# Reordering of the start-up phase across the Activation, Vector and Tensor queues of a graph-attention kernel

A Trainium2 kernel in raw Bass, reviewed for correctness before it was run.

## The reference

~~~python
import numpy as np
import jax
import jax.numpy as jnp
def _softmax(x, axis=-1):
    return jax.nn.softmax(x, axis=axis)
def _gelu(x):
    return jax.nn.gelu(x, approximate=True)
def _silu(x):
    return jax.nn.silu(x)
def _sigmoid(x):
    return jax.nn.sigmoid(x)
def _layernorm(x, axis=-1, eps=1e-05):
    m = jnp.mean(x, axis=axis, keepdims=True)
    v = jnp.var(x, axis=axis, keepdims=True)
    return (x - m) / jnp.sqrt(v + eps)
def _scatter_add(tgt, idx, src, axis=0):
    return tgt.at[idx].add(src)
def _segment_sum(src, seg, n):
    return jax.ops.segment_sum(src, seg, n)
kernel_name = 'mk_adj_preln_d1_adj_r2_48ab88'
def setup_inputs(seed: int=0):
    np.random.seed(seed)
    _w = jnp.asarray
    def _rec_inputs():
        import jax
        import jax.numpy as jnp
        _gk = jax.random.key(seed)
        x = -0.0005207 + 1.001 * jax.random.normal(jax.random.fold_in(_gk, 1), (8192, 128), jnp.float32)
        _w = (1.0 + jnp.arange(8192, dtype=jnp.float32)) ** (-0.5)
        _w = _w / _w.mean()
        _pij = jnp.clip(0.00195312 * _w[:, None] * _w[None, :], 0.0, 1.0)
        _a = jax.random.uniform(jax.random.fold_in(_gk, 2), (8192, 8192)) < _pij
        adj = _a.astype(jnp.int32)
        return (x, adj)
    x, adj = _rec_inputs()
    def _L0_gnn_setup():
        import jax, jax.numpy as jnp
        import numpy as np
        ALPHA = 0.2
        NEG_INF = -9000000000000000.0
        key = jax.random.key(seed)
        k1, k2, k3, k4 = jax.random.split(key, 4)
        N, F_in, F_out = (4096, 128, 128)
        x = jax.random.normal(k1, (N, F_in), dtype=jnp.float32)
        adj = jax.random.randint(k2, (N, N), 0, 2, dtype=jnp.int32)
        W = jax.random.normal(k3, (F_in, F_out), dtype=jnp.float32) * (1.0 / np.sqrt(F_in))
        a = jax.random.normal(k4, (2 * F_out, 1), dtype=jnp.float32) * 0.05
        return {'x': x, 'adj': adj, 'W': W, 'a': a}
    _L0_gnn_all = _L0_gnn_setup()
    _L0_gnn_in = {k: v for k, v in _L0_gnn_all.items() if k in ('W', 'a')}
    del _L0_gnn_all
    return {'x': x, 'adj': adj, 'L0_gnn_W': _L0_gnn_in['W'], 'L0_gnn_a': _L0_gnn_in['a']}
def reference(x, adj, L0_gnn_W, L0_gnn_a):
    import jax
    import jax.numpy as jnp
    def _L0_gnn_ref(x, adj, W, a):
        import jax, jax.numpy as jnp
        import numpy as np
        ALPHA = 0.2
        NEG_INF = -9000000000000000.0
        h = x @ W
        F_out = h.shape[1]
        a1 = a[:F_out, 0]
        a2 = a[F_out:, 0]
        s1 = h @ a1
        s2 = h @ a2
        e = jax.nn.leaky_relu(s1[:, None] + s2[None, :], negative_slope=ALPHA)
        scores = jnp.where(adj > 0, e, NEG_INF)
        attention = jax.nn.softmax(scores, axis=1)
        h_prime = attention @ h
        return jax.nn.elu(h_prime)
    h = jnp.maximum(_layernorm(x, axis=-1), 0.0)
    x = x + _L0_gnn_ref(h, adj, L0_gnn_W, L0_gnn_a)
    return x
_drawn_inputs = setup_inputs
def setup_inputs(seed=0):
    import zlib
    import numpy as np
    out = dict(_drawn_inputs(seed))
    spreads = {}
    factors = {}
    for name, (base, spread) in spreads.items():
        noise = np.random.default_rng([zlib.crc32(name.encode()), seed]).standard_normal(out[name].shape)
        drawn = base * np.exp(spread * noise) if base else spread * noise
        out[name] = jnp.asarray(drawn.astype(out[name].dtype))
    for name, factor in factors.items():
        out[name] = (out[name] * factor).astype(out[name].dtype)
    return out
~~~

## The kernel before

This version passed the check below.

Parts that the change does not touch are left out, as marked.

~~~python
import concourse.bass as bass
from concourse import mybir
from contextlib import ExitStack
dt = mybir.dt
ALU = mybir.AluOpType
ACT = mybir.ActivationFunctionType
AX = mybir.AxisListType
RMAX = bass.bass_isa.ReduceOp.max
ALPHA = 0.2
EPS = 1e-5
PLUS, MINUS = 0x20, 0x10
NOEDGE = PLUS | MINUS
PLUS4, MINUS4 = PLUS * 0x01010101, MINUS * 0x01010101
MINUS_RESCALE = 4.0
FP16_TOP = 32768.0
def build(nc, x, adj, W, a, out):
    N, F = x.shape
    P = 128
    NB = N // P
    NQ = 4
    QC = N // NQ
    NH = 2
    CC = QC // NH
    NS = 4
    NT = CC // 128
    NK = 4
    NJ = NH * NT * NK
    NI = NB // 2
    CH = 2 * NH
    R = F + 1
    CW = CC // 4
    G = NJ // NK
    XP = 4
    GP = G // XP
# ... lines 35 to 37 left out
    out_tiles = out.rearrange("(b p) f -> p b f", p=P)
    adj_view = adj.rearrange("(b s a) (g h c) -> g h a b s c", s=NS, a=32, g=NQ, h=NH)
    ctx = ExitStack()
    with ctx:
        def sb(name, shape, d):
            return ctx.enter_context(nc.sbuf_tensor(name, shape, d))
        def bank(name):
            return ctx.enter_context(nc.psum_tensor(name, [P, 512], f32))
        def sem(name):
            return ctx.enter_context(nc.semaphore(name))
        raw = sb("raw", [P, CH * NS * CC], dt.int32)
        noedge = sb("noedge", [P, NH, NS * CC], dt.uint8)
        code = sb("code", [P, NH, NS * CC], dt.int8)
        minus = sb("minus", [P, NH, NS * CW], u32)
        plus = sb("plus", [P, NH, NS * CW], u32)
        uv = sb("uv", [P, NJ, 4 * R], f16)
        s2row = sb("s2row", [P, QC], f32)
        s1bias = sb("s1bias", [P, NB, NS], f32)
        a_plus = sb("a_plus", [P, NB], f32)
        a_now = sb("a_now", [P, 2], f32)
# ... lines 58 to 75 left out
        small = sb("small", [P, 13], f32)
        hn_t_high = sb("hn_t_high", [P, G // 2, NK * P], f32)
        bexp = sb("bexp", [P, 2, NJ], f32)
        bscaled = sb("bscaled", [P, 2, NJ], f32)
        uv_more = sb("uv_more", [P, 2, NK, F], f32)
        zmax = sb("zmax", [P, 3, NB], f32)
        hn = sb("hn", [P, 4, NQ, F], f32)
        slot_words = NS * CC
        raw_slot = [raw[:, q * slot_words:(q + 1) * slot_words].rearrange("p (s c) -> p s c", s=NS)
                    for q in range(CH)]
        uv_flat = uv[:, :, :].rearrange("p j c -> p (j c)")
        x_sb = uv_flat[:, 0:2 * NB * F].bitcast(f32).rearrange("p (m g f) -> p m g f", g=NQ, f=F)
        low_start = 3 * NJ // 4 * 4 * R
        hn_t_low = uv_flat[:, low_start:low_start + N].bitcast(f32).rearrange("p (m n) -> p m n", n=NK * P)
        hn_t = [hn_t_low[:, m, :] for m in range(G // 2)] + [hn_t_high[:, m, :] for m in range(G // 2)]
        ring2 = [t[:, :, :].rearrange("p i c -> p (i c)")[:, 0:NK * F].rearrange("p (k f) -> p k f", f=F)
                 for t in (scaled_plus, both)]
        uv32 = [[hn[:, 0, :, :], hn[:, 1, :, :]], [hn[:, 2, :, :], hn[:, 3, :, :]], ring2,
                [uv_more[:, w, :, :] for w in range(2)]]
        UVR = len(uv32)
# ... lines 96 to 110 left out
        s2_ps = acc_plus
        s1b_ps = acc_minus[0][:, 0:NS * NB]
        s1_ps = acc_minus[1]
        misc_ps = acc_minus[1]
        mean_ps = acc_minus[1][:, 0:F]
        x_landed = [sem(f"x_landed{i}") for i in range(XP)]
        w_landed = sem("w_landed")
        adj_landed = [sem(f"adj_landed{q}") for q in range(CH)]
# ... lines 119 to 172 left out
        FINISH_STEPS = 10
        S_ACT = 1
        S_DVE = NS - S_ACT
        block = ctx.enter_context(nc.Block())
        def parity(n, q):
            return q % 2 if isinstance(n, int) and n == 0 else q // NH
        def half(n, q):
            return q // 2 if isinstance(n, int) and n == 0 else q % NH
        def load_adj(eng, n, q, quarters):
            for g in quarters:
                eng.dma_start(raw_slot[q][32 * g:32 * g + 32, :, :],
                              adj_view[g, half(n, q), :, 2 * n + parity(n, q), :, :]).then_inc(adj_landed[q], 16)
        def load_x(eng, i, quarters):
            for g in quarters:
                eng.dma_start(x_sb[:, GP * i:GP * (i + 1), g, :], x_quarters[g, :, GP * i:GP * (i + 1), :])\
                    .then_inc(x_landed[i], 16)
        def by_set(group):
            return group.rearrange("f (k g b) -> f k g b", k=NK, g=NQ)
        def by_node(bank_):
            return bank_[:, :].rearrange("f (g b k) -> f k g b", g=NQ, k=NK)
        def by_quarter(row, i):
            return row.rearrange("p (g t) -> p g t", g=NQ)[:, :, NK * XP * i:NK * XP * (i + 1)]
        def lows_pool(gr):
            return gr + 1 + (gr + 1) // 2
        def lows_dve(gr):
            return gr // 2 + 1
        def low_part(eng, gr, w):
            lo = uv[:, NK * gr:NK * gr + NK, 2 * R * w + R:2 * R * w + R + F]
            hi = uv[:, NK * gr:NK * gr + NK, 2 * R * w:2 * R * w + F]
            return eng.tensor_tensor(lo, uv32[gr % UVR][w], hi, ALU.subtract)
        @block.sync
        def _(sp):
            sp.dma_start(w_sb[:, :], W).then_inc(w_landed, 16)
            for i in range(2):
                sp.dma_start(a_sb[:, i:i + 1], a[i * F:(i + 1) * F, :]).then_inc(w_landed, 16)
            for i in range(XP):
                load_x(sp, i, range(NQ))
            for q in range(CH):
# ... lines 211 to 233 left out
        def _(pool):
# ... lines 235 to 239 left out
            for g in range(NQ):
                for q in range(NQ):
                    pool.tensor_copy(sel[:, g, q, :], ident[:, 32 * g:32 * g + 32]).then_inc(ident_ready, 1)
            for i in range(XP):
                gr = GP * i + GP - 1
                part = slice(NQ * gr, NQ * gr + NQ)
                def along(row):
                    return ln[:, row, part].rearrange("p (g o) -> p g o", o=1).to_broadcast([P, NQ, F])
                pool.wait_ge(rstd_ready, i + 1)
                if i:
# ... lines 250 to 262 left out
        def _(act):
            def edge_bytes(n, q, load=None, first=False):
                c = CH * n + q
                slot = q % 2
                if load is not None:
                    act.wait_ge(noedge_dve, c - 1)
                    act.wait_ge(noedge_act, c - 1)
                    load_adj(act, *load, (2, 3))
                act.wait_ge(adj_landed[q], 64 * n + 64)
                if not first:
                    act.wait_ge(code_turned, c - 1)
                act.activation(noedge[:, slot, S_DVE * CC:].bitcast(dt.int8),
                               raw_slot[q][:, S_DVE:, :].rearrange("p s c -> p (s c)"),
                               ACT.Sign, scale=2.0, bias=small[:, 7:8]).then_inc(noedge_act, 1)
            def signs(n, q, groups):
                h, slot = half(n, q), q % 2
                for s in groups:
                    act.activation(code[:, slot, s * CC:(s + 1) * CC], s2row[:, h * CC:(h + 1) * CC],
                                   ACT.Sign, bias=s1bias_at(n, q, s)).then_inc(signs_ready, 1)
            def chunk(n, q, load=None):
                edge_bytes(n, q, load)
                signs(n, q, range(NS))
            def s1bias_at(n, q, s):
                b = 2 * n + parity(n, q)
                return s1bias[:, bass.ds(b, 1), s:s + 1].rearrange("p b s -> p (b s)")
            def scale_plus(pair, par):
                first = isinstance(pair, int) and pair == 0
                act.wait_ge(chunk_summed, CH * pair + (3 + par if first else NH * par + NH))
                act.wait_ge(pair_factors, pair + 1)
                act.activation(scaled_plus[:, par, :], acc_plus[par][:, 0:2 * R], ACT.Copy,
# ... lines 293 to 299 left out
            def root(i):
                part = slice(i * NB // XP, (i + 1) * NB // XP)
                act.wait_ge(var_ready, i + 1)
                act.activation(ln[:, 2, part], ln[:, 1, part], ACT.Sqrt).then_inc(root_ready, 1)
            def normalise(gr):
                act.wait_ge(rstd_ready, gr // GP + 1)
                if gr >= 4:
                    act.wait_ge(turned, gr - 3)
                for g in range(NQ):
                    b = NQ * gr + g
                    ins = act.activation(hn[:, gr % 4, g, :], x_sb[:, gr, g, :], ACT.Identity,
                                         scale=ln[:, 7, b:b + 1], bias=ln[:, 3, b:b + 1])
                ins.then_inc(hn_act, 1)
            def evacuate(gr):
                act.wait_ge(turned, gr + 1)
                act.activation(by_set(hn_t[gr]), by_node(work[gr % 4]), ACT.Relu,
                               accum_out=colsum[:, gr:gr + 1]).then_inc(evac_act, 1)
            def s2_rows(i):
                act.wait_ge(s2_mm, i + 1)
                act.activation(s2row[:, 512 * i:512 * (i + 1)].rearrange("p (m b k) -> p m k b", k=NK, b=32),
                               s2_ps[i % 2][:, :].rearrange("p (m k b) -> p m k b", k=NK, b=32),
                               ACT.Copy).then_inc(s2_copied, 1)
            root(0)
            for gr in range(G):
                if gr % GP != GP - 1:
                    normalise(gr)
                if gr % GP == 1 and gr // GP + 1 < XP:
                    root(gr // GP + 1)
                if gr == 3:
                    act.wait_ge(weights_step, 4)
                    act.activation(small[:, 3:4], small[:, 2:3], ACT.Sqrt, scale=float(F)).then_inc(bound_root, 1)
                if gr >= 2 and gr % 2:
                    evacuate(gr - 2)
                if gr in (9, 13):
                    s2_rows(gr // 4 - 2)
            act.wait_ge(minus_one, 1)
            act.activation(small[:, 12:13], small[:, 7:8], ACT.Exp)
            edge_bytes(0, 0, first=True)
            edge_bytes(0, 1, first=True)
            evacuate(G - 1)
            s2_rows(2)
            s2_rows(3)
            act.wait_ge(s1bias_ready, 1)
            signs(0, 0, range(NS))
            def high_parts(gr):
                for w in range(2):
                    act.wait_ge(uv32_ready, 2 * gr + w + 1)
                    act.activation(uv[:, NK * gr:NK * gr + NK, 2 * R * w:2 * R * w + F],
                                   uv32[gr % UVR][w], ACT.Copy).then_inc(high_ready, 1)
            act.wait_ge(s2_turned_parts, XP)
            act.wait_ge(s2_step, 3)
            act.activation(bexp[:, 0, :], s2_turned[:, :, 0], ACT.Exp, bias=small[:, 4:5]).then_inc(bexp_ready, 1)
            act.activation(bexp[:, 1, :], s2_turned[:, :, 0], ACT.Exp, bias=small[:, 5:6],
                           scale=ALPHA).then_inc(bexp_ready, 1)
            high_parts(0)
            signs(0, 1, (0,))
            high_parts(1)
            signs(0, 1, (1,))
            high_parts(2)
            signs(0, 1, (2,))
            high_parts(3)
            signs(0, 1, (3,))
            high_parts(4)
            edge_bytes(0, 2, load=(1, 0))
            high_parts(5)
            signs(0, 2, (0,))
            high_parts(6)
            signs(0, 2, (1,))
            high_parts(7)
            signs(0, 2, (2, 3))
            high_parts(8)
            edge_bytes(0, 3, load=(1, 1))
            high_parts(9)
            signs(0, 3, (0,))
            high_parts(10)
            signs(0, 3, (1,))
            high_parts(11)
            signs(0, 3, (2, 3))
            high_parts(12)
            edge_bytes(1, 0, load=(1, 2))
            high_parts(13)
            signs(1, 0, (0,))
            high_parts(14)
            signs(1, 0, (1,))
            high_parts(15)
            signs(1, 0, (2, 3))
            act.wait_ge(s2_step, 6)
            act.activation(a_plus[:, :], zmax[:, 1, :], ACT.Exp).then_inc(aexp_ready, 1)
            act.activation(a_minus[:, :], zmax[:, 2, :], ACT.Exp).then_inc(aexp_ready, 1)
            chunk(1, 1, load=(1, 3))
            act.wait_ge(aexp_ready, 1)
            fetch_factors(0)
            scale_plus(0, 0)
            scale_plus(0, 1)
            chunk(1, 2, load=(2, 0))
            chunk(1, 3, load=(2, 1))
            elu_exponential(0)
            def iteration(n, last=False):
                chunk(n, 0, load=(n, 2))
                fetch_factors(n - 1)
                scale_plus(n - 1, 0)
                chunk(n, 1, load=(n, 3))
                chunk(n, 2, load=None if last else (n + 1, 0))
                scale_plus(n - 1, 1)
                chunk(n, 3, load=None if last else (n + 1, 1))
                elu_exponential(n - 1)
            with act.Fori(2, NI - 1) as n:
                iteration(n)
            iteration(NI - 1, last=True)
            act.wait_ge(plus_scaled, NB - 2)
            fetch_factors(NI - 1)
            scale_plus(NI - 1, 0)
            scale_plus(NI - 1, 1)
            elu_exponential(NI - 1)
        @block.vector
        def _(dve):
            dve.memset(ones[:, :], 1.0).then_inc(ones_ready, 1)
            dve.memset(small[:, 7:8], -1.0).then_inc(minus_one, 1)
            step = [0]
            def after(ins):
                step[0] += 1
                ins.then_inc(stats_step, 1)
                dve.wait_ge(stats_step, step[0])
            def variances(i):
                part = slice(i * NB // XP, (i + 1) * NB // XP)
                dve.wait_ge(x_landed[i], 16 * NQ)
                for b in range(i * NB // XP, (i + 1) * NB // XP):
                    ins = dve.bn_stats(stats[:, b, :], x_sb[:, b // NQ, b % NQ, :])
                after(ins)
                mean_e, m2_e = stats[:, part, 1], stats[:, part, 2]
                mean_o, m2_o = stats[:, part, 4], stats[:, part, 5]
                dve.tensor_tensor(ln[:, 3, part], mean_e, mean_o, ALU.add)
                dve.tensor_tensor(ln[:, 4, part], mean_e, mean_o, ALU.subtract)
                after(dve.tensor_tensor(ln[:, 5, part], m2_e, m2_o, ALU.add))
                dve.tensor_scalar(ln[:, 0, part], ln[:, 3, part], 0.5, None, ALU.mult)
                dve.tensor_scalar(ln[:, 5, part], ln[:, 5, part], 1.0 / F, EPS, ALU.mult, ALU.add)
                after(dve.tensor_tensor(ln[:, 6, part], ln[:, 4, part], ln[:, 4, part], ALU.mult))
                dve.scalar_tensor_tensor(ln[:, 1, part], ln[:, 6, part], 0.25, ln[:, 5, part],
                                         ALU.mult, ALU.add).then_inc(var_ready, 1)
            def inverse_roots(i):
                part = slice(i * NB // XP, (i + 1) * NB // XP)
                dve.wait_ge(root_ready, i + 1)
                after(dve.reciprocal(ln[:, 3, part], ln[:, 2, part]))
                after(dve.tensor_tensor(ln[:, 4, part], ln[:, 3, part], ln[:, 3, part], ALU.mult))
                after(dve.tensor_tensor(ln[:, 5, part], ln[:, 4, part], ln[:, 1, part], ALU.mult))
                after(dve.tensor_scalar(ln[:, 6, part], ln[:, 5, part], -0.5, 1.5, ALU.mult, ALU.add))
                after(dve.tensor_tensor(ln[:, 7, part], ln[:, 6, part], ln[:, 3, part], ALU.mult))
                dve.scalar_tensor_tensor(ln[:, 3, part], ln[:, 0, part], -1.0, ln[:, 7, part],
                                         ALU.mult, ALU.mult).then_inc(rstd_ready, 1)
            def evacuate(groups):
# ... lines 450 to 466 left out
            def bound():
# ... lines 468 to 470 left out
                dve.reciprocal(small[:, 6:7], h_bound[:, :]).then_inc(weights_step, 1)
            def s1_turn(i):
                dve.wait_ge(s1_mm, i + 1)
                if i:
                    dve.wait_ge(s1_spread_mm, i)
                dve.transpose(s1_turned[:, :, :], s1_ps[:, :].rearrange("p (t a) -> p t a", a=32))\
                    .then_inc(s1_transposed, 1)
            def s1_copy(i):
                dve.wait_ge(s1_spread_mm, i + 1)
                dve.tensor_copy(by_quarter(s1bias[:, :, :].rearrange("p b s -> p (b s)"), i),
# ... lines 481 to 484 left out
            def s2_turn(i):
                if i == 0:
                    dve.wait_ge(hn_act, GP - 1)
                    dve.wait_ge(hn_pool, 1)
                dve.transpose(s2_turned[:, 16 * i:16 * (i + 1), :].rearrange("p (t k) a -> p t k a", k=NK),
                              s2row[:, 512 * i:512 * (i + 1)].rearrange("p (t b k) -> p t k b", b=32, k=NK))\
                    .then_inc(s2_turned_parts, 1)
            def denominators(h):
                sets = slice(NJ // NH * h, NJ // NH * (h + 1))
                for w in range(2):
                    dve.tensor_scalar(uv[:, sets, 2 * R * w + F], bexp[:, w, sets], FP16_TOP, None,
                                      ALU.mult).then_inc(den_ready, 1)
                dve.wait_ge(den_ready, 4 * h + 2)
                for w in range(2):
                    dve.scalar_tensor_tensor(uv[:, sets, 2 * R * w + R + F], bexp[:, w, sets], FP16_TOP,
                                             uv[:, sets, 2 * R * w + F], ALU.mult, ALU.subtract)\
                        .then_inc(den_ready, 1)
            def constants():
                dve.wait_ge(s1bias_ready, XP)
                for s in range(NS):
                    rows = slice(32 * s, 32 * s + 32)
                    ins = dve.tensor_copy(s1col[rows, :], s1bias[rows, :, s])
# ... lines 507 to 512 left out
                dve.tensor_scalar(zmax[:, 2, :], zmax[:, 0, :], ALPHA - 1.0, 0.0, ALU.mult, ALU.min)\
                    .then_inc(s2_step, 1)
            def edge_bytes(n, q, first=False):
                c = CH * n + q
                slot = q % 2
                dve.wait_ge(adj_landed[q], 64 * n + 64)
                if not first:
                    dve.wait_ge(code_ready, c - 1)
                dve.tensor_scalar(noedge[:, slot, 0:S_DVE * CC],
                                  raw_slot[q][:, 0:S_DVE, :].rearrange("p s c -> p (s c)"),
                                  0.0, float(NOEDGE), ALU.is_le, ALU.mult).then_inc(noedge_dve, 1)
            def codes(n, q):
                c = CH * n + q
                slot = q % 2
                dve.wait_ge(noedge_dve, c + 1)
                dve.wait_ge(noedge_act, c + 1)
                dve.wait_ge(signs_ready, NS * c + NS)
                dve.scalar_tensor_tensor(code_words[slot], code_words[slot], MINUS4, noedge_words[slot],
                                         ALU.bitwise_xor, ALU.bitwise_or).then_inc(code_ready, 1)
            def masks(n, q, first=False):
                c = CH * n + q
                slot = q % 2
                dve.wait_ge(code_ready, c + 1)
                if not first:
                    dve.wait_ge(chunk_summed, c - 1)
                dve.transpose(minus[:, slot, :].rearrange("p (t s a) -> p s t a", s=NS, a=32),
                              code_words[slot].rearrange("p (s t b) -> p s t b", s=NS, b=32))\
                    .then_inc(code_turned, 1)
                dve.wait_ge(code_turned, c + 1)
                dve.tensor_scalar(plus[:, slot, :], minus[:, slot, :], PLUS4, PLUS4,
                                  ALU.bitwise_and, ALU.bitwise_xor).then_inc(masks_ready, 1)
                dve.tensor_scalar(minus[:, slot, :], minus[:, slot, :], MINUS4, MINUS4,
                                  ALU.bitwise_and, ALU.bitwise_xor).then_inc(masks_ready, 1)
            def chunk(n, q):
                edge_bytes(n, q)
                codes(n, q)
                masks(n, q)
            def add_minus(b, par):
                dve.wait_ge(plus_scaled, b + 1)
# ... lines 552 to 577 left out
            def finish_elu(pair):
# ... lines 579 to 585 left out
                dve.wait_ge(xres_landed, 16 * pair + 16)
            def put_result(pair, first=False):
                if not first:
                    dve.wait_ge(result_stored, 16 * pair)
                dve.tensor_tensor(result[:, :, :], elu1[:, :, :], xres[:, :, :], ALU.add)\
                    .then_inc(result_ready, 1)
            variances(0)
            inverse_roots(0)
            weights()
            variances(1)
            weights_end()
            evacuate((0,))
            inverse_roots(1)
            bound()
            variances(2)
            evacuate((2,))
            inverse_roots(2)
            evacuate((4,))
            variances(3)
            inverse_roots(3)
            evacuate((6,))
            s1_turn(0)
            edge_bytes(0, 0, first=True)
            evacuate((8,))
            s2_largest(0)
            s2_turn(0)
            s1_copy(0)
            evacuate((10,))
            s1_turn(1)
            s2_largest(1)
            s2_turn(1)
            evacuate((12,))
            s1_copy(1)
            edge_bytes(0, 1, first=True)
            evacuate((14,))
            s1_turn(2)
            s2_largest(2)
            s2_turn(2)
            s2_largest(3)
            dve.wait_ge(s2_maxima, XP)
            dve.reduce_max(small[:, 0:1], small[:, 8:12], AX.X).then_inc(s2_step, 1)
            s2_turn(3)
            dve.wait_ge(s2max_ready, 1)
            dve.tensor_scalar(small[:, 4:5], small[:, 1:2], -1.0, None, ALU.mult).then_inc(s2_step, 1)
            dve.tensor_scalar(small[:, 5:6], small[:, 1:2], -ALPHA, None, ALU.mult).then_inc(s2_step, 1)
            s1_turn(3)
            dve.wait_ge(evac_act, G // 2)
            dve.wait_ge(evac_dve, G // 2)
            dve.reduce_sum(colmean[:, :], colsum[:, :], AX.X).then_inc(mean_step, 1)
            dve.wait_ge(mean_step, 1)
            dve.tensor_scalar(colmean_rep, ones[:, :], colmean[:, :], 1.0 / N,
                              ALU.mult, ALU.mult).then_inc(mean_step, 1)
            s1_copy(2)
            dve.wait_ge(bexp_ready, 2)
            dve.wait_ge(weights_step, 6)
            for w in range(2):
                dve.tensor_scalar(bscaled[:, w, :], bexp[:, w, :], small[:, 6:7], FP16_TOP,
                                  ALU.mult, ALU.mult).then_inc(bscaled_ready, 1)
            dve.wait_ge(bscaled_ready, 2)
            def scaled_factors(gr):
                dve.wait_ge(h_mm, gr + 1)
                if gr >= UVR:
                    dve.wait_ge(low_pool, lows_pool(gr - UVR))
                    if gr % 2 == 0:
                        dve.wait_ge(low_dve, lows_dve(gr - UVR))
                h4 = work[gr % 4][:, :].rearrange("p (k f) -> p k f", k=NK)
                for w in range(2):
                    factor = bscaled[:, w, NK * gr:NK * gr + NK].rearrange("p (k o) -> p k o", o=1)\
                        .to_broadcast([P, NK, F])
                    dve.tensor_tensor(uv32[gr % UVR][w], h4, factor, ALU.mult).then_inc(uv32_ready, 1)
            def low(gr):
                dve.wait_ge(high_ready, 2 * gr + 2)
                low_part(dve, gr, 1).then_inc(low_dve, 1)
            scaled_factors(0)
            denominators(0)
            codes(0, 0)
            low(0)
            s1_copy(3)
            masks(0, 0, first=True)
            scaled_factors(1)
            scaled_factors(2)
            dve.wait_ge(mean_mm, 1)
            dve.tensor_copy(mean_h[:, :], mean_ps).then_inc(mean_step, 1)
            scaled_factors(3)
            low(2)
            scaled_factors(4)
            codes(0, 1)
            masks(0, 1, first=True)
            scaled_factors(5)
            low(4)
            edge_bytes(0, 2)
            scaled_factors(6)
            scaled_factors(7)
            dve.wait_ge(h_mm, G // 2)
            denominators(1)
            low(6)
            constants()
            codes(0, 2)
            scaled_factors(8)
            scaled_factors(9)
            masks(0, 2)
            low(8)
            edge_bytes(0, 3)
            scaled_factors(10)
            scaled_factors(11)
            low(10)
            codes(0, 3)
            scaled_factors(12)
            masks(0, 3)
            low(12)
            scaled_factors(13)
            edge_bytes(1, 0)
            scaled_factors(14)
            scaled_factors(15)
            low(14)
            codes(1, 0)
            masks(1, 0)
            dve.wait_ge(aexp_ready, 2)
            dve.tensor_scalar(a_minus[:, :], a_minus[:, :], MINUS_RESCALE, None, ALU.mult).then_inc(aexp_ready, 1)
            dve.wait_ge(aexp_ready, 3)
            add_minus(0, 0)
            add_minus(1, 1)
            def iteration(n, first=False):
                if not first:
                    chunk(n, 0)
                chunk(n, 1)
                if not first:
                    add_minus(2 * n - 1, 1)
                finish(n - 1)
                chunk(n, 2)
                chunk(n, 3)
                finish_elu(n - 1)
                put_result(n - 1, first=first)
                add_minus(2 * n, 0)
            iteration(1, first=True)
            with dve.Fori(2, NI) as n:
                iteration(n)
            add_minus(NB - 1, 1)
            finish(NI - 1)
            finish_elu(NI - 1)
            put_result(NI - 1)
        @block.tensor
        def _(pe):
            pe.wait_ge(w_landed, 48)
            pe.wait_ge(ident_ready, 2)
            pe.transpose(misc_ps[:, 0:F], w_sb[:, :], ident[:, :]).then_inc(pe_weights, 1)
            pe.wait_ge(weights_step, 2)
            pe.matmul(misc_ps[:, 256:256 + F], ones[:, :], w_sq, start=True, stop=True)\
                .then_inc(pe_weights, 1)
            pe.matmul(misc_ps[:, 128:130], w_t, a_sb[:, :], start=True, stop=True).then_inc(pe_weights, 1)
            def evacuated(upto):
                if upto >= 1:
                    pe.wait_ge(evac_dve, (upto + 1) // 2)
                if upto >= 2:
                    pe.wait_ge(evac_act, upto // 2)
            def scores_along(i):
                evacuated(4 * i + 4)
                if i >= 2:
                    pe.wait_ge(s2_copied, i - 1)
                part = hn_t_low if i < 2 else hn_t_high[:, :, :]
                view = part.rearrange("f m (k g b) -> f g (m k) b", k=NK, g=NQ)
                first = GP * NK * (i % 2)
                for g in range(NQ):
                    ins = pe.matmul(s2_ps[i % 2][32 * g:32 * g + 32, :], wa_rep[:, 1, :],
                                    view[:, g, first:first + GP * NK, :], start=True, stop=True)
                ins.then_inc(s2_mm, 1)
                if i:
                    pe.wait_ge(s1_transposed, i)
                view = part.rearrange("f m (k g b) -> f g m b k", k=NK, g=NQ)
                first = GP * (i % 2)
                for g in range(NQ):
                    ins = pe.matmul(s1_ps[32 * g:32 * g + 32, :], wa_rep[:, 0, :],
                                    view[:, g, first:first + GP, :, :], start=True, stop=True)
                ins.then_inc(s1_mm, 1)
            def s1_spread(i):
                pe.wait_ge(s1_transposed, i + 1)
                if i:
                    pe.wait_ge(s1bias_ready, i)
                pe.wait_ge(ident_ready, 2 + NQ * NQ)
                for g in range(NQ):
                    ins = pe.matmul(by_quarter(s1b_ps, i)[:, g, :], sel[:, g, :, :].rearrange("p q a -> p (q a)"),
                                    s1_turned[:, :, 0], start=True, stop=True)
                ins.then_inc(s1_spread_mm, 1)
            def h_group(gr):
                if gr >= 4:
                    pe.wait_ge(uv32_ready, 2 * gr - 6)
                for k in range(NK):
                    ins = pe.matmul(work[gr % 4][:, P * k:P * (k + 1)], hn_t[gr][:, P * k:P * (k + 1)],
                                    w_sb[:, :], start=True, stop=True)
                ins.then_inc(h_mm, 1)
            for gr in range(G):
                if gr % GP == GP - 1:
                    pe.wait_ge(hn_pool, gr // GP + 1)
                else:
                    pe.wait_ge(hn_act, gr + 1 - gr // GP)
                evacuated(gr - 3)
                for k in range(NQ):
                    ins = pe.transpose(work[gr % 4][:, P * k:P * (k + 1)], hn[:, gr % 4, k, :], ident[:, :])
                ins.then_inc(turned, 1)
                if gr == GP + 2:
                    pe.wait_ge(weights_step, 4)
                if gr % GP == 2 and gr >= GP:
                    scores_along(gr // GP - 1)
                if gr % GP == 0 and gr >= 2 * GP:
                    s1_spread(gr // GP - 2)
            scores_along(XP - 1)
            for gr in range(4):
                h_group(gr)
            s1_spread(XP - 2)
            s1_spread(XP - 1)
            pe.wait_ge(mean_step, 2)
            pe.matmul(mean_ps, colmean_rep, w_sb[:, :], start=True, stop=True).then_inc(mean_mm, 1)
            plus8 = [plus[:, i, :].bitcast(dt.float8e4).rearrange("p (t i k) -> p t k i", t=NT, k=NK)
                     for i in range(2)]
            minus8 = [minus[:, i, :].bitcast(dt.float8e4).rearrange("p (t i k) -> p t k i", t=NT, k=NK)
                      for i in range(2)]
            def products(par, slot, gr):
                for k in range(NK):
                    j = NK * gr + k
                    ends = dict(start=(j == 0), stop=(j == NJ - 1))
                    pe.matmul(acc_plus[par][:, 0:2 * R], plus8[slot][:, gr % NT, k, :], uv[:, j, 0:2 * R], **ends)
                    ins = pe.matmul(acc_minus[par][:, 0:2 * R], minus8[slot][:, gr % NT, k, :],
                                    uv[:, j, 2 * R:4 * R], **ends)
                return ins
            def chunk(n, q):
                pe.wait_ge(masks_ready, 2 * CH * n + 2 * q + 2)
                pe.ldweights(uv[:, 0, 0:P], tile_position=(0, 0))
                for t in range(NT):
                    ins = products(q // NH, q % 2, NT * (q % NH) + t)
                ins.then_inc(chunk_summed, 1)
            pe.wait_ge(s2_copied, XP)
            pe.wait_ge(s1bias_ready, XP)
            def first_products(par, gr):
                pe.wait_ge(low_pool, lows_pool(gr))
                pe.wait_ge(low_dve, lows_dve(gr))
                if gr % NT == 0:
                    pe.wait_ge(den_ready, 4 * (gr // NT) + 4)
                    pe.wait_ge(masks_ready, 4 * (gr // NT) + 2 * par + 2)
                ins = products(par, par, gr)
                if gr % NT == NT - 1:
                    ins.then_inc(chunk_summed, 1)
            for first in range(0, G, NT):
                for gr in range(first, first + 4):
                    if gr + 4 < G:
                        h_group(gr + 4)
                    first_products(0, gr)
                if first == 0:
                    pe.wait_ge(mean_step, 3)
                for gr in range(first + 4, first + 8):
                    if gr + 4 < G:
                        h_group(gr + 4)
                    first_products(0, gr)
                    first_products(1, gr - 4)
                for gr in range(first + 4, first + 8):
                    first_products(1, gr)
            with pe.Fori(1, NI) as n:
                for q in range(CH):
                    if q % NH == 0:
                        pe.wait_ge(both_added, 2 * n + q // NH - 1)
                    chunk(n, q)
_INS = ['x', 'adj', 'L0_gnn_W', 'L0_gnn_a']
def kernel(**inputs):
# ... lines 848 to 852 left out
    for name in _INS:
        arr = _np.ascontiguousarray(inputs[name])
        arrays[f"in_{name}_dram"] = arr
        args.append(nc.dram_tensor(f"in_{name}_dram", arr.shape, mybir.dt.from_np(arr.dtype),
                                   kind="ExternalInput").ap())
    args.append(nc.dram_tensor("out_dram", tuple(inputs['x'].shape), dt.float32, kind="ExternalOutput").ap())
    build(nc, *args)
    r = _run(nc, [arrays], core_ids=[0])
    return r.results[0]["out_dram"]
~~~

## The change

The change reschedules the prologue so that the first products and the first finished pair start sooner. The last quarter of the s1 scores (its matmul, turn, spread and copy) moves off the critical path, behind the first two feature groups and the first masks. Sign work on ACT is split around the exponentials and around the first scaling. On the Vector engine, scaled factors, codes, masks and constants are interleaved differently, and the score matmuls become two functions, so that s2 can run ahead of s1.

~~~diff
--- before.py
+++ after.py
@@ -339,9 +339,9 @@
             evacuate(G - 1)
             s2_rows(2)
             s2_rows(3)
             act.wait_ge(s1bias_ready, 1)
-            signs(0, 0, range(NS))
+            signs(0, 0, (0, 1))
             def high_parts(gr):
                 for w in range(2):
                     act.wait_ge(uv32_ready, 2 * gr + w + 1)
                     act.activation(uv[:, NK * gr:NK * gr + NK, 2 * R * w:2 * R * w + F],
@@ -350,8 +350,9 @@
             act.wait_ge(s2_step, 3)
             act.activation(bexp[:, 0, :], s2_turned[:, :, 0], ACT.Exp, bias=small[:, 4:5]).then_inc(bexp_ready, 1)
             act.activation(bexp[:, 1, :], s2_turned[:, :, 0], ACT.Exp, bias=small[:, 5:6],
                            scale=ALPHA).then_inc(bexp_ready, 1)
+            signs(0, 0, (2, 3))
             high_parts(0)
             signs(0, 1, (0,))
             high_parts(1)
             signs(0, 1, (1,))
@@ -385,12 +386,14 @@
             signs(1, 0, (2, 3))
             act.wait_ge(s2_step, 6)
             act.activation(a_plus[:, :], zmax[:, 1, :], ACT.Exp).then_inc(aexp_ready, 1)
             act.activation(a_minus[:, :], zmax[:, 2, :], ACT.Exp).then_inc(aexp_ready, 1)
-            chunk(1, 1, load=(1, 3))
             act.wait_ge(aexp_ready, 1)
             fetch_factors(0)
+            edge_bytes(1, 1, load=(1, 3))
+            signs(1, 1, (0,))
             scale_plus(0, 0)
+            signs(1, 1, (1, 2, 3))
             scale_plus(0, 1)
             chunk(1, 2, load=(2, 0))
             chunk(1, 3, load=(2, 1))
             elu_exponential(0)
@@ -627,16 +630,14 @@
             s2_turn(3)
             dve.wait_ge(s2max_ready, 1)
             dve.tensor_scalar(small[:, 4:5], small[:, 1:2], -1.0, None, ALU.mult).then_inc(s2_step, 1)
             dve.tensor_scalar(small[:, 5:6], small[:, 1:2], -ALPHA, None, ALU.mult).then_inc(s2_step, 1)
-            s1_turn(3)
             dve.wait_ge(evac_act, G // 2)
             dve.wait_ge(evac_dve, G // 2)
             dve.reduce_sum(colmean[:, :], colsum[:, :], AX.X).then_inc(mean_step, 1)
             dve.wait_ge(mean_step, 1)
             dve.tensor_scalar(colmean_rep, ones[:, :], colmean[:, :], 1.0 / N,
                               ALU.mult, ALU.mult).then_inc(mean_step, 1)
-            s1_copy(2)
             dve.wait_ge(bexp_ready, 2)
             dve.wait_ge(weights_step, 6)
             for w in range(2):
                 dve.tensor_scalar(bscaled[:, w, :], bexp[:, w, :], small[:, 6:7], FP16_TOP,
@@ -656,20 +657,22 @@
             def low(gr):
                 dve.wait_ge(high_ready, 2 * gr + 2)
                 low_part(dve, gr, 1).then_inc(low_dve, 1)
             scaled_factors(0)
+            codes(0, 0)
             denominators(0)
-            codes(0, 0)
             low(0)
-            s1_copy(3)
             masks(0, 0, first=True)
             scaled_factors(1)
+            s1_turn(3)
+            s1_copy(2)
             scaled_factors(2)
+            scaled_factors(3)
+            s1_copy(3)
+            low(2)
+            scaled_factors(4)
             dve.wait_ge(mean_mm, 1)
             dve.tensor_copy(mean_h[:, :], mean_ps).then_inc(mean_step, 1)
-            scaled_factors(3)
-            low(2)
-            scaled_factors(4)
             codes(0, 1)
             masks(0, 1, first=True)
             scaled_factors(5)
             low(4)
@@ -678,23 +681,23 @@
             scaled_factors(7)
             dve.wait_ge(h_mm, G // 2)
             denominators(1)
             low(6)
+            scaled_factors(8)
+            codes(0, 2)
             constants()
-            codes(0, 2)
-            scaled_factors(8)
             scaled_factors(9)
-            masks(0, 2)
             low(8)
             edge_bytes(0, 3)
             scaled_factors(10)
+            masks(0, 2)
             scaled_factors(11)
             low(10)
+            scaled_factors(12)
             codes(0, 3)
-            scaled_factors(12)
+            scaled_factors(13)
             masks(0, 3)
             low(12)
-            scaled_factors(13)
             edge_bytes(1, 0)
             scaled_factors(14)
             scaled_factors(15)
             low(14)
@@ -737,26 +740,28 @@
                 if upto >= 1:
                     pe.wait_ge(evac_dve, (upto + 1) // 2)
                 if upto >= 2:
                     pe.wait_ge(evac_act, upto // 2)
-            def scores_along(i):
+            def quarters_of(i):
+                part = hn_t_low if i < 2 else hn_t_high[:, :, :]
+                sets = part.rearrange("f m (k g b) -> f g (m k) b", k=NK, g=NQ)
+                nodes = part.rearrange("f m (k g b) -> f g m b k", k=NK, g=NQ)
+                first = GP * (i % 2)
+                return sets[:, :, NK * first:NK * (first + GP), :], nodes[:, :, first:first + GP, :, :]
+            def s2_along(i):
                 evacuated(4 * i + 4)
                 if i >= 2:
                     pe.wait_ge(s2_copied, i - 1)
-                part = hn_t_low if i < 2 else hn_t_high[:, :, :]
-                view = part.rearrange("f m (k g b) -> f g (m k) b", k=NK, g=NQ)
-                first = GP * NK * (i % 2)
                 for g in range(NQ):
                     ins = pe.matmul(s2_ps[i % 2][32 * g:32 * g + 32, :], wa_rep[:, 1, :],
-                                    view[:, g, first:first + GP * NK, :], start=True, stop=True)
+                                    quarters_of(i)[0][:, g, :, :], start=True, stop=True)
                 ins.then_inc(s2_mm, 1)
+            def s1_along(i):
                 if i:
                     pe.wait_ge(s1_transposed, i)
-                view = part.rearrange("f m (k g b) -> f g m b k", k=NK, g=NQ)
-                first = GP * (i % 2)
                 for g in range(NQ):
                     ins = pe.matmul(s1_ps[32 * g:32 * g + 32, :], wa_rep[:, 0, :],
-                                    view[:, g, first:first + GP, :, :], start=True, stop=True)
+                                    quarters_of(i)[1][:, g, :, :, :], start=True, stop=True)
                 ins.then_inc(s1_mm, 1)
             def s1_spread(i):
                 pe.wait_ge(s1_transposed, i + 1)
                 if i:
@@ -784,15 +789,19 @@
                 ins.then_inc(turned, 1)
                 if gr == GP + 2:
                     pe.wait_ge(weights_step, 4)
                 if gr % GP == 2 and gr >= GP:
-                    scores_along(gr // GP - 1)
+                    s2_along(gr // GP - 1)
+                    s1_along(gr // GP - 1)
                 if gr % GP == 0 and gr >= 2 * GP:
                     s1_spread(gr // GP - 2)
-            scores_along(XP - 1)
-            for gr in range(4):
-                h_group(gr)
+            s2_along(XP - 1)
+            h_group(0)
+            h_group(1)
+            s1_along(XP - 1)
             s1_spread(XP - 2)
+            h_group(2)
+            h_group(3)
             s1_spread(XP - 1)
             pe.wait_ge(mean_step, 2)
             pe.matmul(mean_ps, colmean_rep, w_sb[:, :], start=True, stop=True).then_inc(mean_mm, 1)
             plus8 = [plus[:, i, :].bitcast(dt.float8e4).rearrange("p (t i k) -> p t k i", t=NT, k=NK)
~~~

## The check

The check is the build for the chip, then a run in the instruction-level simulator with its race detector on. The run must end, and the outputs must be finite and agree with the reference within bounds. The ways it can end:

A. it passes
B. a data race: two accesses to the same memory (SBUF, PSUM or DRAM) that nothing orders, a PSUM bank conflict among them
C. a semaphore race: a wait that different increments can meet, or an increment or clear that is not ordered with a wait and can change what the wait sees
D. deadlock or hang: instructions wait on each other for ever, whether the build finds the cycle, the simulator stops, or the run times out
E. NaN or inf turns up in an output or on the way
F. wrong values: finite, but they differ from the reference by more than the check allows
G. a read of memory that was never written or still holds another tile's data, or an access out of bounds
H. the build refuses the kernel: no space, an operand or instruction that the hardware rules do not allow, or a check of the builder such as low-precision accumulation
I. the chip stops the program with an error

## The review, before the run

Sizes: G=16, GP=XP=NS=NK=4, NT=8, CH=4, UVR=4.

**s1 pipeline (largest move).**
- PE now runs `s2_along(3)`, h0, h1, `s1_along(3)`, `s1_spread(2)`, h2, h3, `s1_spread(3)`, mean.
- `s1_along(3)` overwrites `acc_minus[1]` after `s1_transposed` ≥ 3, which is `s1_turn(2)`, early on DVE.
- `s1_spread(2)` needs `s1bias_ready` ≥ 2, also early.
- DVE reaches `s1_turn(3)` after `scaled_factors(1)`. It needs `s1_mm` 4 and `s1_spread_mm` 3. The DVE work before it needs only `h_mm` 2 from PE, so there is no cycle.
- `s1_spread(3)` waits for `s1_transposed` 4 and `s1bias_ready` 3. `s1_copy(2)` stands before `scaled_factors(2)`, so both arrive.
- `s1_copy(3)` precedes `scaled_factors(4)`, which needs h4. PE issues h4 only after `pe.wait_ge(s1bias_ready, XP)`. The order is right.

**PSUM.**
- `acc_minus[0]`: each spread waits for the previous copy, and the products wait for `s1bias_ready` 4.
- `acc_minus[1]`: the mean matmul follows `s1_transposed` 4. `mean_h` is copied after `mean_mm`. The par-1 products wait for `mean_step` 3, which precedes `scaled_factors(5)`. Until then PE needs at most `uv32_ready` 8 for h7, and ten are done.
- `work`: `s2_along(3)` still calls `evacuated(16)` before h0.

**First codes.** `codes(0, 0)` needs `signs_ready` 4. ACT issues signs 2 and 3 after `bexp` and before `high_parts(0)`. `bexp` depends on s2 work already done, so nothing waits in a circle.

**Later DVE order.**
- `scaled_factors(8)` needs h8, `low_pool` 7 and `low_dve` 3. `low(4)` is the third. PE reaches h8 without `masks(0, 2)`.
- `codes(0, 2)` needs `signs_ready` 12, given after `high_parts(7)`.
- `masks(0, 2)` needs `chunk_summed` 1. That comes from gr 7, whose `low_dve` 4 is `low(6)`.
- h9 to h11 sit before the first wait for `masks_ready` 6, so `scaled_factors(9)` and `(10)` may precede `masks(0, 2)`.
- `scaled_factors(12)` needs `low_dve` 5 (`low(8)`), and h12 precedes `first_products(0, 8)`.
- `scaled_factors(13)` needs h13. That follows `first_products(0, 8)` with `masks_ready` 6 and `den_ready` 8, both done.
- `codes(0, 3)` needs `signs_ready` 16, after `high_parts(11)`. `scaled_factors(11)` precedes it.
- `constants()` still brings `s2_step` to 6 before ACT waits for it.

**uv and hn_t_low.** `denominators(1)` still follows `wait_ge(h_mm, G // 2)`, and `high_parts(12)` comes later still. `scaled_factors(4)` rewrites ring slot 0 only after the pool and DVE lows of group 0.

**ACT tail.**
- `edge_bytes(1, 1)` waits for `code_turned` 4, which covers reuse of code and noedge slot 1 for all four signs.
- `scale_plus(0, 0)` waits for `chunk_summed` 3. PE reached that through `low_pool` 24, so the aliased `scaled_plus` ring slot is dead.
- `signs(1, 1, (1, 2, 3))` has no waits, so `scale_plus(0, 1)` is not held. DVE needs `signs_ready` 24 only after both `add_minus` calls.
- `signs` during the prologue reads s1bias columns 0 to 7. `s1_copy(2)` and `s1_copy(3)` write columns from 32 up, so they are disjoint.

**Views.** `quarters_of` slices `NK * first : NK * (first + GP)`, the same 16 sets as before. The node view is unchanged. No arithmetic changes.

**Least trust.** `masks(0, 0, first=True)`, `scaled_factors(1)`, `(2)` and `(3)` now run before the last reads of `s1_turned` and `sel`; the first two also run before `s1_along(3)` is known to be done with `wa_rep`. Before the change, `s1_copy(3)` preceded all four. If one of those tensors were a view into `minus`/`plus` slot 0, `scaled_plus`, `both` or `uv_more`, this would be a race. Their declarations are not shown, and SBUF is nearly full (about 204 KB in the visible tensors), so aliases exist. The low uv sets are excluded, since `denominators(0)` was already unordered with `s1_spread(3)`. `colmean_rep` cannot lie in mask slot 0 for a like reason, but `scaled_factors(3)` into `uv_more` is newly ahead of the `mean_mm` wait.

All visible orderings close.

A 77%, B 13%, C 1%, D 4%, E 1%, F 2%, G 1%, H 1%, I 0%.

Forecast: A.

## The result

The version passed the check.

## Which parts matter

Each of these was run through the same check:

- the change without its part at lines 343 to 343 (from `signs(0, 0, range(NS))`) of the kernel before: failed with a data race ("RaceCondition: Single-core race (core 0) / WRITE(code) without proper synchronization with prior op WRITE(code) which is Activation instruction #71, but this WRITE is only synchronized with Activation instructions through #68. / Prior Instruction I-403 : ACT Activation out=[dt.int8@code_set+2048:[[8192, 128], [1, 1024]]] in=[dt.float32@s2row_set:[[2048, 128], [1, 1024]], dt.float32@s1bias_set+2:[[256, 128], [1, 1]], 1, 0] func=ActivationFunctionType.Sign  update:S[signs_ready]++1")
- the change without its part at lines 354 to 393 (from `high_parts(0)`) of the kernel before: deadlocked ("DeadlockException: Deadlock detected! / simulate(): machine quiescent with 39 timeline(s) still parked — deadlock: /   core 0 I-1031: parked on SemWait { wait: SyncWait { sync_type: semaphore, id: 149, ant_name: Some("signs_ready"), wait_mode: sem_ge_imm, wait_value: Some(4), wait_reg: None }, receive_overhead_ns: 7 }")

## Why

**The split signs of chunk (0, 0).** DVE runs `scaled_factors(0)`, then `codes(0, 0)`, which waits for `signs_ready` 4, and only later `scaled_factors(1)`. ACT issues `signs(0, 0, (0, 1))`, the two `bexp` exponentials, `signs(0, 0, (2, 3))`, then `high_parts(0)`. The waits ahead of the second half, `s2_turned_parts` and `s2_step` 3, are fed by DVE instructions that stand before `scaled_factors(0)`. So all four increments arrive, each from one of the four groups of this chunk.

Both halves were tested by leaving one out.
- Without the new second half (that part also covers the ACT tail), the run deadlocked with an instruction parked on `signs_ready` 4. In the code shown, that threshold belongs to `codes(0, 0)`. ACT gives two increments, passes `high_parts(0)`, gives a third in `signs(0, 1, (0,))`, then waits in `high_parts(1)` for `uv32_ready` 3. That comes from `scaled_factors(1)`, which stands behind the parked `codes(0, 0)`. The printed message names only the wait; the ACT side is read from the code.
- With the old `signs(0, 0, range(NS))` kept, groups 2 and 3 are written twice. The detector reported WRITE(code) against a prior ACT write at `code_set+2048`, which is group 2 of slot 0 (2 × CC = 2048). The message does not name the engine of the later write. By a count of the ACT activations in the code, #68 is `s2_rows(3)` and #71 is the first write of group 2, so the later write is read here as the second one on ACT, which comes after the wait on `s2_turned_parts`; program order did not count as ordering. By the code, `signs_ready` would also reach 4 before the second writes, so `codes(0, 0)` would no longer be ordered after them.

**The last s1 quarter.** PE runs h0, h1, `s1_along(3)`, `s1_spread(2)`, h2, h3, `s1_spread(3)`. DVE runs `scaled_factors(1)`, `s1_turn(3)`, `s1_copy(2)`, `scaled_factors(2)`, `scaled_factors(3)`, `s1_copy(3)`, `scaled_factors(4)`. `s1_turn(3)` waits for `s1_mm` 4 and `s1_spread_mm` 3, and of DVE, PE needs only earlier work to give them. `s1_spread(3)` waits for `s1_transposed` 4 and `s1bias_ready` 3, both produced before `scaled_factors(2)`.

The margin is one call. PE issues h4 only after `pe.wait_ge(s1bias_ready, XP)`. Had `s1_copy(3)` stood behind `scaled_factors(4)`, DVE would wait for h4 while PE waited for that copy (not run).

**Bank `acc_minus[1]`.** After the weight work it holds the s1 scores, then the mean, then the par-1 products. The mean matmul follows `s1_spread(3)`, which has waited for the last turn. The par-1 products follow `pe.wait_ge(mean_step, 3)`. The copy of the mean now stands after `scaled_factors(4)`. Before that wait PE needs at most `uv32_ready` 8, for h7, and DVE has given ten by then. The same copy placed behind `scaled_factors(8)` would close a cycle, because h8 lies past the wait (not run).

**The split of chunk (1, 1).** `edge_bytes(1, 1)` runs first and waits for `code_turned` 4, which frees slot 1 after chunk (0, 3). The groups `(0,)` and `(1, 2, 3)` make four. `scale_plus(0, 0)` stands between them and waits for `chunk_summed` 3. Of the masks, PE needs those of the first four chunks for that, and none of chunk (1, 1). DVE asks for the signs of (1, 1) only after both `add_minus` calls.

**Not settled.** No run isolates the s1 move, the DVE interleaving, the PE split or the ACT tail. The full pass shows that they work together. Aliases in the lines left out drew no race report in that pass.

## On a chip

The pass says nothing of whether the new order is faster; no timing is shown. Accesses by two engines to one PSUM bank and quadrant at the same time are not arbitrated on the chip: they raise an error and can leave wrong data, as the Trainium skill's page "PSUM — Partial Sum Buffer" states. The code's semaphores on the accumulator and work banks are what guards against that, and no chip run is shown.

## The review in hindsight

The forecast was right. The step that the runs bear out is "ACT issues signs 2 and 3 after `bexp` and before `high_parts(0)`", together with the finding that `bexp` depends only on earlier work. The run without that second half deadlocked on exactly the wait the step closes.

The s1 walk was also sound. It found that `s1_copy(3)` must precede `scaled_factors(4)` because h4 sits behind `s1bias_ready` 4.

One real gap is small. The review counted the sign increments but never said that each group is written exactly once. The run that kept the old full call failed on just that, as an ACT write against an earlier ACT write.

"`signs` during the prologue reads s1bias columns 0 to 7" is also loose. `signs(1, 0)` and `signs(1, 1)` have b = 2 and read columns 8 to 11. The conclusion stands, since the late copies start at column 32.

The aliasing doubt under "Least trust" was reasonable and was closed by the pass, not by a line of code shown.

## What to carry to other kernels

When one call that feeds a counting semaphore is split in two, check that every piece is issued exactly once and that all pieces stand before the producer's next wait on work queued behind the consumer. Here a missing piece deadlocked and a repeated piece raced. Outside the Tensor engine, do not count program order on one engine as ordering for two writes of the same bytes: the detector reported even two ACT instructions.
